# A change to a kernel

A Trainium2 kernel in raw Bass. Each change is traced through the code before it is run; then its result is given, and at the end why.

## The inputs

From the reference program:

~~~python
kernel_name = 'mk_gnn_preln_d2_gnn_r8_d3d61d'
~~~

The reference program's inputs, by name, type and shape:

~~~text
x: float32 [1250, 1024]
src: int32 [20000]
dst: int32 [20000]
edge_weight: float32 [20000]
L0_gnn_wenc: float32 [500, 1024]
L0_gnn_benc: float32 [500]
L0_gnn_wdec: float32 [1024, 500]
L0_gnn_bdec: float32 [1024]
L0_gnn_conv_weight: float32 [500, 500]
L0_gnn_lin_weight: float32 [500, 500]
L1_gnn_W: float32 [1024, 1024]
L1_gnn_b: float32 [1024]
~~~

## The kernel

This version passes the check below. Parts that the changes do not touch are left out, as marked.

~~~python
from contextlib import ExitStack
import concourse.bass as bass
from concourse import mybir
ALU = mybir.AluOpType
ACT = mybir.ActivationFunctionType
AX = mybir.AxisListType.X
F32 = mybir.dt.float32
F32R = mybir.dt.float32r
F16 = mybir.dt.float16
BF16 = mybir.dt.bfloat16
I32 = mybir.dt.int32
N = 1250
E = 20000
DIM = 1024
EMB = 500
PB = 125
NB = 10
FB = 4
KB = 8
NG = 5
GN = 250
# ... lines 22 to 29 left out
HW = NWIN // 2 + 1
# ... lines 31 to 33 left out
GSCALE = 1024.0
MAGIC = 12582912.0
CH = E // PB
NT = 1264
# ... lines 38 to 43 left out
R1 = 5984
RA = R1 + 13120
A_SLOT = 10016
RC = RA + NG * A_SLOT
RH = RC + 25024
H_SLOT = 8000
RW = RH + NG * H_SLOT
RZ = RW + 32000
Z_SLOT = 16000
RN = RZ + 2 * Z_SLOT
RX = RN + 4064
RG = RW + NB * 4096
RB = RG + NB * 4096
REND = 225152
QUART = 8192
UNIT = 2016
RFREE = R1 + 7 * QUART
# ... lines 61 to 65 left out
    def __init__(self, sem, events, by=1):
        self.sem = sem
        self.by = by
        self.events = list(events)
        self.values = {e: (i + 1) * by for i, e in enumerate(self.events)}
        self.n = 0
    def at(self, *event):
        return self.sem, self.values[event]
    def up(self, *event):
        assert self.events[self.n] == event, (self.events[self.n], event)
        self.n += 1
        return self.sem, self.by
class Steps:
    def __init__(self, sem):
        self.sem = sem
        self.n = 0
    def up(self):
        self.n += 1
        return self.sem, 1
    def now(self):
        return self.sem, self.n
def f32(ap):
    return ap.bitcast(F32)
def build(nc, x, src, dst, ew, dst_s, sd_rows, w_rows, wenc, benc, conv, lin, wdec, W, b, out):
    ctx = ExitStack()
    def sem(name):
        return ctx.enter_context(nc.semaphore(name))
    def signal(name, events, by=1):
        return Signal(sem(name), events, by)
    def at(name, offset, shape, dt):
        return nc.alloc_sbuf_tensor_at(name, shape, dt, offset=SBUF0 + offset)
# ... lines 97 to 115 left out
    stats = small("stats", [128, NB, 2, 6], F32, 4)
    mv = small("mv", [128, NB, 2], F32, 4)
    col = {name: small(name, [128, NB], F32, 4) for name in
# ... lines 119 to 135 left out
    CT = at("CT", RH - NB * 2 * NT, [128, NB, NT], F16)
# ... lines 137 to 139 left out
    hlo, hhi = ([h_all[:, g, i] for g in range(NG)] for i in range(2))
# ... lines 141 to 167 left out
    lnlo = at("lnlo", RZ + Z_SLOT, [128, FB, EMB], F32R)
    lnhi = at("lnhi", RZ + Z_SLOT + 8000, [128, FB, EMB], F32R)
    h2hi = at("h2hi", RW, [128, NB, EMB], F32R)
    h2lo = at("h2lo", RW + 20000, [128, NB, EMB], F32R)
# ... lines 172 to 190 stand in the diff
    RQ = RFREE + 3 * UNIT
    raw_at = {"B11": R1, "B22": R1 + QUART, "B12": R1 + 2 * QUART, "B21": R1 + 3 * QUART, "S1": R1 + 4 * QUART,
              "S6": R1 + 5 * QUART, "S7": R1 + 6 * QUART}
    B32 = {name: at(f"{name}_32", o, [128, 4, 512], F32) for name, o in raw_at.items()}
# ... lines 195 to 218 left out
    ps_all = ctx.enter_context(nc.psum_tensor("ps", [128, 8, 512], F32))
    ps = [ps_all[:, i, :] for i in range(8)]
# ... lines 221 to 238 left out
    assert [i for h in hots for i in h] == list(range(NBATCH))
    turn_at = {2: 2, 3: 2, 4: 6, 5: 7, 6: 9, 7: 10, 8: 13, 9: 14}
# ... lines 241 to 247 stand in the diff
    before8 = {item: SEQ[n - 8] if n >= 8 else None for n, item in enumerate(SEQ)}
    def turn_bank(k, h):
        return 5 - h if k in (1, 3, 5) else 6 + h
    AGGS = ((0, 1), (2,), (3, 4))
    agg_of = [p for p, gs in enumerate(AGGS) for _ in gs]
    def agg_bank(p, fo):
        return (p * FB + fo) % 6
    def agg_put(g, fo):
        n0 = GN * (g - AGGS[agg_of[g]][0])
        return ps[agg_bank(agg_of[g], fo)][0:PB, n0:n0 + GN]
    A_CUT = (5, 5, 8, 5, 5)
    def A_part(g, q):
        return slice(A_CUT[g], NB) if q else slice(0, A_CUT[g])
    def A_hi(g, q):
        return Ahi_mid[q][:, :, :] if g == 2 else Ahi[:, g - AGGS[agg_of[g]][0], A_part(g, q), :]
    A_FIRST = [(g, q) for q in (0, 1) for g in AGGS[0]]
# ... lines 264 to 271 stand in the diff
    KC = [(k, c) for k in range(NB) for c in range(2)]
    d_d5 = signal("d_d5", [()], 16)
# ... lines 274 to 281 left out
    d_wd = signal("d_wd", [()], 16)
    d_c = signal("d_c", one(NB + 1), 16)
    d_ct = signal("d_ct", one(NB), 16)
    d_x1 = [signal(f"d_x1_{k}", [("x",), ("away",), ("biased",)], 16) for k in range(NB)]
# ... lines 286 to 311 left out
    def whi_ok(f, h):
        return whi_p.at(f, h) if (f, h) in whi_p.values else whi_a.at(f, 0)
    wlo_ok = signal("wlo_ok", one(FB))
# ... lines 315 to 321 stand in the diff
    parts_ok = signal("parts_ok", [()])
    got_sum = signal("got_sum", [()])
    flag_ok = signal("flag_ok", [()])
    hot_ok = signal("hot_ok", one(NBATCH))
# ... lines 326 to 328 left out
    cvlo_ok = signal("cvlo_ok", one(2))
    lnhi_ok = signal("lnhi_ok", [()])
    lnlo_ok = signal("lnlo_ok", [()])
    conv_done = signal("conv_done", one(NB))
# ... lines 333 to 360 stand in the diff
    glo_v = signal("glo_v", [(NB - 1, c) for c in range(2)])
    u_done = signal("u_done", [e[1:] for e in SEQ if e[0] == "u"])
    u_put = signal("u_put", [e[1:] for e in SEQ if e[0] == "u"])
    bias_ok = signal("bias_ok", one(NB))
# ... lines 365 to 367 left out
    W_SEQ = [e[1:] for e in SEQ if e[0] == "w"]
# ... lines 369 to 391 left out
    vs, As, gs = Steps(sem("vector_step")), Steps(sem("scalar_step")), Steps(sem("general_step"))
    def sync(q):
# ... lines 394 to 434 left out
        for k in range(NB):
            q.wait_ge(*diagC.at(k))
# ... lines 437 to 443 stand in the diff
        q.dma_start(bb[0:PB, :], b.to_broadcast([PB, DIM])).then_inc(*d_bb.up())
        q.wait_ge(*va_ok.at(NB - 1))
# ... lines 446 to 452 left out
        with q.If(general > 0):
            for k in range(NB):
# ... lines 455 to 461 stand in the diff
            q.dma_start(B32[name][:, :, :], W[int(name[1]) - 1, int(name[2]) - 1]).then_inc(*load.up())
        for k in range(NB):
            q.wait_ge(*bias_ok.at(k))
            q.dma_start(x1_d[k], x1[0:PB, k, :]).then_inc(*d_x1[k].up("away"))
# ... lines 466 to 471 left out
        for k in range(NB):
            q.wait_ge(*d_x1[k].at("away"))
            q.dma_start(x1b[0:PB, k, :], x1_d[k]).then_inc(*d_x1[k].up("biased"))
        for u in range(NG):
            for m, half, c in FINAL:
                k, cs = 2 * u + half, slice(512 * c, 512 * c + 512)
# ... lines 478 to 491 left out
    def gpsimd(p):
# ... lines 493 to 508 left out
        for f, h in whi_p.events:
            ks = slice(4 * h, 4 * h + 4)
            p.wait_ge(*d_we[f].at())
            p.tensor_copy(wehi[f][:, ks, :], we32[f][:, ks, :]).then_inc(*whi_p.up(f, h))
# ... lines 513 to 516 left out
        with p.If(general > 0):
# ... lines 518 to 520 left out
            p.iota(gi_d[0:PB, :], [[1, N]], base=0, channel_multiplier=0, allow_small_or_imprecise_dtypes=True
                   ).then_inc(*g_made.up(0))
# ... lines 523 to 540 stand in the diff
            one_of, other, op = {5: ((0, 0), (0, 1), ALU.add), 2: ((1, 0), (1, 1), ALU.add), 1: ((0, 0), (1, 1), ALU.add),
                                 6: ((1, 0), (0, 0), ALU.subtract), 7: ((0, 1), (1, 1), ALU.subtract)}[m]
            if u:
                p.wait_ge(*w_done.at(u - 1, m))
            p.tensor_tensor(S32[m][:, :, :], quarter(u, *one_of), quarter(u, *other), op).then_inc(*S_ok.up(u, m))
        def row_lo(u, m):
            i = {3: 0, 4: 1}.get(m)
            of = S32[m][:, :, :] if i is None else quarter(u, i, i)
            o_ap = Slo[m][:, :, :] if i is None else Ulo[u][:, 4 * i:4 * i + 4, i * PB:i * PB + PB]
            p.wait_ge(*Shi_ok.at(u, m))
            p.tensor_tensor(o_ap, of, f32(Shi[W_SEQ.index((u, m)) % 6][:, :, :]), ALU.subtract).then_inc(*Slo_ok.up(u, m))
# ... lines 552 to 571 left out
    def scalar(a):
# ... lines 573 to 594 left out
        def z_relu(k, h):
            kw = dict(scale=col["rstd"][0:PB, k:k + 1], bias=col["nb"][0:PB, k:k + 1])
            part = xn[k % NXN][0:PB, 512 * h:512 * h + 512]
            a.wait_ge(*norm_ok.at(norm_of[k]))
            a.activation(part, part, ACT.Relu, **kw).then_inc(*relu_a.up(k, h))
# ... lines 600 to 607 left out
        def enc_sigmoid(s):
            g, f = SLOTS[s][1:]
            a.wait_ge(*enc_done.at(g, f))
# ... lines 611 to 618 stand in the diff
            bank = 3 + u % 3
            v = ps[bank][0:PB, 0:500].rearrange("p (w x l a) -> p x a w l", w=WD, x=2, l=WD, a=NB)
            g, d0 = divmod(u * 25, GN)
# ... lines 622 to 625 left out
        def conv_evac_hi(k):
            a.wait_ge(*conv_done.at(k))
            a.activation(h2hi[0:PB, k, :], ps[(NE + k) % 3][0:PB, 0:EMB], ACT.Copy).then_inc(*h2hi_ok.up(k))
# ... lines 629 to 636 left out
        for s, slot in enumerate(SLOTS):
# ... lines 638 to 652 left out
            half = (len(done) + 1) // 2
# ... lines 654 to 681 left out
            if s in (17, 18):
                js = slice(2 * s - 34, 2 * s - 32)
                a.wait_ge(*d_cv.at())
                a.activation(cvhi[:, js, :], cv32[:, js, :], ACT.Copy).then_inc(*cvhi_ok.up(s - 17))
            if s == 19:
                a.wait_ge(*d_lin.at())
                a.activation(lnhi[:, :, :], ln32[:, :, :], ACT.Copy).then_inc(*lnhi_ok.up())
            if slot[0] == "conv":
                conv_evac_hi(slot[1])
        def split_A(g, q):
# ... lines 692 to 694 left out
                a.wait_ge(*conv_done.at(NB - 1))
            if g > 2:
# ... lines 697 to 706 stand in the diff
                a.wait_ge(*deg_a.at(k - 2))
            a.activation(vjunk[0:PB, :], C[0:PB, k, :], ACT.Copy, accum_out=col["deg"][0:PB, k:k + 1]
# ... lines 709 to 711 left out
        for k in range(0, NB, 2):
            degree(k)
# ... lines 714 to 745 stand in the diff
            a.activation(U_all[:, us[0]:us[-1] + 1, k, :],
                         ps[bank8["u", p, k]][:, 0:len(us) * GN].rearrange("p (g n) -> p g n", n=GN), ACT.Copy
                         ).then_inc(*u_put.up(p, k))
        def W_hi(m):
# ... lines 750 to 753 left out
            if ORDER.index(m) < 5:
                for k in range(2 * ORDER.index(m), 2 * ORDER.index(m) + 2):
                    a.wait_ge(*d_x1[k].at("away"))
            a.activation(Bhi[m][:, :, :], B32[B_OF[m]][:, :, :], ACT.Copy).then_inc(*Bhi_ok.up(m))
        def row_hi(u, m):
# ... lines 759 to 761 left out
            if m in (3, 4):
                i = m - 3
                a.wait_ge(*u_put.at(u // 2, KB - 1))
                of = U32[u][:, 4 * i:4 * i + 4, i * PB:i * PB + PB]
            else:
                a.wait_ge(*S_ok.at(u, m))
                of = S32[m][:, :, :]
# ... lines 769 to 789 left out
        for i in range(2):
            cs = slice(256 * i, 256 * i + 256)
            a.wait_ge(*half_ok.at(i))
            a.dma_start(out[k * PB + 120:(k + 1) * PB, cs], x1b[120:PB, k, cs]).then_inc(*d_side.up(i))
    def vector(v):
# ... lines 795 to 816 left out
        def with_eps(c0, c1, scale=1.0):
            return v.tensor_scalar(col["ve"][0:PB, c0:c1], mv[0:PB, c0:c1, 1], scale, EPS, ALU.mult, ALU.add)
        def norm_step(n):
            c0, c1 = NORMS[n]
            cs = slice(c0, c1)
# ... lines 822 to 854 left out
        def z_lo(k, hs=(0, 1)):
            g, i = divmod(k, 2)
            for h in hs:
                o_ap = zlo[g % 2][:, 4 * h:4 * h + 4, i * PB:i * PB + PB]
# ... lines 859 to 896 left out
        def edge_keys():
            src_i = sdw[0:HW, :, 0, :]
            K = [k[0:HW] for k in kf]
# ... lines 900 to 920 left out
            v.tensor_reduce(got[0:HW, :], K[5].rearrange("p a e -> p (a e)"), AX, ALU.add).then_inc(*key_ok.up("got"))
        def edge_weights():
            K = [k[0:HW] for k in kf]
# ... lines 924 to 927 left out
            v.tensor_tensor(K[0], ww[0:HW], kb[0:HW, 2], ALU.subtract).then_inc(*vs.up())
            v.wait_ge(*vs.now())
            v.tensor_copy(kb[0:HW, 3], K[0]).then_inc(*vs.up())
            v.wait_ge(*vs.now())
# ... lines 932 to 939 stand in the diff
        norm_stats(1)
        norm_step(0)
# ... lines 942 to 1001 left out
        with v.If(general > 0):
# ... lines 1003 to 1022 left out
            for k in range(NB):
# ... lines 1024 to 1048 left out
                for half in range(2):
# ... lines 1050 to 1053 left out
                    v.tensor_copy(g_clt[0:PB, 5 * half:5 * half + 5, :], view[:, 0:5, :]).then_inc(*g_take.up(k, f"turn{half}"))
# ... lines 1055 to 1062 left out
            last_lo()
        def split_A(g, q):
# ... lines 1065 to 1074 stand in the diff
            v.wait_ge(*diagC.at(k))
            v.tensor_reduce(col["deg"][0:PB, k:k + 1], C[0:PB, k, :], AX, ALU.add).then_inc(*deg_v.up(k))
        y, t, t2, deg = (col[name][0:PB, :] for name in ("ry", "rt", "rt2", "dr"))
        v.wait_ge(*deg_a.at(NB - 2))
        v.wait_ge(*deg_v.at(NB - 1))
        v.tensor_tensor(deg, col["deg"][0:PB, :], col["degx"][0:PB, :], ALU.add).then_inc(*dr_ok.up())
        v.wait_ge(*sq_ok.at())
        v.reciprocal(y, col["sq"][0:PB, :]).then_inc(*vs.up())
        v.wait_ge(*vs.now())
        v.tensor_tensor(t, y, y, ALU.mult).then_inc(*vs.up())
        v.wait_ge(*vs.now())
        v.tensor_tensor(t2, t, deg, ALU.mult).then_inc(*vs.up())
        v.wait_ge(*vs.now())
        v.tensor_scalar(t, t2, -0.5, 1.5, ALU.mult, ALU.add).then_inc(*vs.up())
        v.wait_ge(*vs.now())
        v.tensor_tensor(col["dinv"][0:PB, :], t, y, ALU.mult).then_inc(*dinv_ok.up())
# ... lines 1091 to 1100 stand in the diff
                for k in range(3 * fo, min(NB, 3 * fo + 3)):
                    if k:
# ... lines 1103 to 1112 stand in the diff
            v.tensor_scalar(col["dr"][0:PB, :], col["dinv"][0:PB, :], GSCALE, None, ALU.mult).then_inc(*gs.up())
            for j in range(3):
                v.wait_ge(*gs.now())
                ins = v.tensor_copy(dq[0:PB, :, j], col["dr"][0:PB, :])
                if j < 2:
                    ins.then_inc(*gs.up())
                    v.wait_ge(*gs.now())
                    v.tensor_tensor(col["dr"][0:PB, :], col["dr"][0:PB, :], dq[0:PB, :, j], ALU.subtract).then_inc(*gs.up())
# ... lines 1121 to 1126 left out
            v.tensor_scalar(col["vx"][0:PB, :], col["dr"][0:PB, :], 1.0 / GSCALE, None, ALU.mult).then_inc(*gs.up())
            v.wait_ge(*gs.now())
        v.wait_ge(*va_ok.at(NB - 1))
        v.tensor_tensor(col["vx"][0:PB, :], col["va"][0:PB, :], col["vx"][0:PB, :], ALU.add).then_inc(*vs.up())
# ... lines 1131 to 1149 stand in the diff
            if n == 1:
                v.tensor_tensor(t, y, y, ALU.mult).then_inc(*vs.up())
            if n == 2:
                v.tensor_tensor(t2, t, var, ALU.mult).then_inc(*vs.up())
            if n == 3:
                v.tensor_scalar(t, t2, -0.5, 1.5, ALU.mult, ALU.add).then_inc(*vs.up())
# ... lines 1156 to 1193 stand in the diff
        v.wait_ge(*dsc_ready)
        for k in range(NB):
            v.wait_ge(*(glo_p.at(k, 1) if k < NB - 1 else glo_v.at(k, 1)))
            v.scalar_tensor_tensor(x1[0:PB, k, :], bb[0:PB, :], col["vb"][0:PB, k:k + 1], x1[0:PB, k, :], ALU.mult, ALU.add
                                   ).then_inc(*bias_ok.up(k))
        v.tensor_scalar(col["dr"][0:PB, :], col["dsc"][0:PB, :], -1.0, None, ALU.mult).then_inc(*vs.up())
        minus_ready = vs.now()
        def W_sum(m, o, one_of, other, op):
            v.tensor_tensor(B32[o][:, :, :], B32[one_of][:, :, :], B32[other][:, :, :], op).then_inc(*Bsum_ok.up(m))
# ... lines 1203 to 1241 left out
    def tensor(t):
        def mm(o_ap, lhsT, rhs, start, stop):
            return t.matmul(o_ap, lhsT, rhs, start=start, stop=stop)
# ... lines 1245 to 1268 left out
        def enc(s, ws):
            g, f = SLOTS[s][1:]
            i = g % 2
            o_ap = slot_bank(s)[0:PB, 0:GN]
# ... lines 1273 to 1325 left out
        def conv_block(s, ws):
# ... lines 1327 to 1332 left out
            for j in range(FB):
                L, H = hlo[g][0:PB, j, n0:n0 + PB], hhi[g][0:PB, j, n0:n0 + PB]
# ... lines 1335 to 1348 left out
        def adj_window(w):
# ... lines 1350 to 1357 left out
            S, bank = s_hot[r][:, q, :, g], ps[3 + u % 3]
# ... lines 1359 to 1407 left out
        def count_again():
# ... lines 1409 to 1412 left out
            for k in range(NB):
# ... lines 1414 to 1433 left out
                for half in range(2):
# ... lines 1435 to 1437 left out
                    ins.then_inc(*g_sums.up(k, f"turn{half}"))
        def agg_sums(step, fo):
            n = len(AGGS[step])
            return ps[agg_bank(step, fo)][0:PB, 0:n * GN].rearrange("p (g n) -> p g n", n=GN)
# ... lines 1442 to 1448 stand in the diff
                t.wait_ge(*A_put.at(NU - 1))
            o_ap, fs = agg_sums(step, fo), slice(fo * PB, fo * PB + PB)
# ... lines 1451 to 1453 left out
            for j in range(FB):
                H, L = h_all[0:PB, gs, 1, j, :], h_all[0:PB, gs, 0, j, :]
# ... lines 1456 to 1460 left out
        def agg_edges(step, fo):
            o_ap, fs = agg_sums(step, fo), slice(fo * PB, fo * PB + PB)
            g0, last = AGGS[step][0], AGGS[step][-1]
            for k in range(NB):
                hi, lo = h2hi[0:PB, k, fs], h2lo[0:PB, k, fs]
                H = Ahi_mid[k // 8][0:PB, k % 8:k % 8 + 1, :] if step == 1 else Ahi[0:PB, :, k, :]
                L = A_lo[0:PB, g0:last + 1, k * GN:(k + 1) * GN]
# ... lines 1468 to 1481 left out
        def degrees_extra():
            t.wait_ge(*g_dq.at())
            for k in range(NB):
                i = k % 2
                t.wait_ge(*clt_in[i].at("v", k))
                for d in range(NB):
# ... lines 1488 to 1518 stand in the diff
        def u_mm(k, bank, p, d):
            us = PAIRS[p]
            o_ap, ct = bank[:, 0:len(us) * GN], CT[0:PB, d, us[0] * GN:(us[-1] + 1) * GN]
            ks = slice(k * 128, (k + 1) * 128)
# ... lines 1523 to 1525 left out
            if p == 0:
                t.wait_ge(*(glo_p.at(d, 1) if d < NB - 1 else glo_v.at(d, 1)))
# ... lines 1528 to 1540 left out
        def u_group(p, extra):
# ... lines 1542 to 1552 left out
            for k in range(KB):
                bank = bank_of(("u", p, k))
# ... lines 1555 to 1559 left out
        def w_product(u, m):
            o_ap = bank_of(("w", u, m))[0:PB, 0:512]
            H = Shi[W_SEQ.index((u, m)) % 6]
            i = {3: 0, 4: 1}.get(m)
            L = Slo[m] if i is None else Ulo[u][:, 4 * i:4 * i + 4, i * PB:i * PB + PB]
# ... lines 1565 to 1577 left out
        def last_product(u, m):
            H, L = Shi[W_SEQ.index((u, m)) % 6], Slo[m]
# ... lines 1580 to 1584 left out
            for i, done in enumerate((half_done, w_done)):
                cs, bank = slice(256 * i, 256 * i + 256), banks[i]
# ... lines 1587 to 1629 left out
def _layout(x, src, dst, edge_weight, L0_gnn_wenc, L0_gnn_benc, L0_gnn_wdec, L0_gnn_bdec, L0_gnn_conv_weight,
            L0_gnn_lin_weight, L1_gnn_W, L1_gnn_b):
    import numpy as np
    x, src, dst, ew, wenc, benc, wdec, bdec, conv, lin, W, b = (np.asarray(a) for a in (
# ... lines 1634 to 1642 left out
    wd = np.zeros((128, FB, DIM), wdec.dtype)
    wd[:PB] = wdec.T.reshape(FB, PB, DIM).transpose(1, 0, 2)
    wd[PB, 0] = bdec
    laid = {
# ... lines 1647 to 1650 left out
        "w_rows": windows(ew, 0),
        "wenc": wenc.reshape(FB, PB, KB, 128).transpose(0, 3, 2, 1),
# ... lines 1653 to 1659 stand in the diff
    return {name: np.ascontiguousarray(laid[name]) for name in _INS}
def kernel(**inputs):
# ... lines 1662 to 1673 left out
~~~

## The check

Each version is built for the chip and then run in the instruction-level simulator with its race detector on. The run must end, and the outputs must be finite and agree with the reference within bounds. A version can fail by a data race, a semaphore race, a deadlock, NaN or inf, wrong values, a read of memory that it has not written, or a refusal by the build. The simulator fills memory that was never written with NaN and refuses most reads of bytes that still belong to an earlier tile.

## Change 1, to the kernel above

~~~diff
--- before.py
+++ after.py
@@ -172,19 +172,27 @@
     Ahi = at("Ahi", RX, [128, 2, NB, GN], F32R)
     Ahi_mid = [at("Ahi_mid_0", RZ + 8000, [128, 8, GN], F32R), at("Ahi_mid_1", RN, [128, 2, GN], F32R)]
     assert RN + 2000 <= RX
-    oulo = [at("oulo_0", R1, [128, FB, GN], F32R)] + hlo[:NG - 1]
-    ouhi = [at("ouhi_0", R1 + 4000, [128, FB, GN], F32R)] + hhi[:NG - 1]
-    wd32 = at("wd32", RA, [128, FB, DIM], F32)
-    wdlo = at("wdlo", RA, [128, FB, DIM], F32R)
-    wdhi = [at(f"wdhi_{j}", o, [128, DIM], F32R) for j, o in enumerate(
-        [RA + 16384 + j * 4096 for j in range(3)] + [RH + 4 * H_SLOT])]
-    assert 16384 + 3 * 4096 <= 3 * A_SLOT
+    ou = [at(f"ou_{g}", RH + g * H_SLOT, [128, FB, GN], F32) for g in range(NG)]
+    oulo = [at(f"oulo_{g}", RH + g * H_SLOT, [128, FB, GN], F32R) for g in range(NG)]
+    oS = [at(f"oS_{g}", RH + g * H_SLOT + 4000, [128, 4, 2, PB], F32) for g in range(NG)]
+    oSlo = [at(f"oSlo_{g}", RH + g * H_SLOT + 4000, [128, 4, 2, PB], F32R) for g in range(NG)]
+    ohi = [at(f"ohi_{g}", RG + g * 8192, [128, 7, 2, PB], F32R) for g in range(NG)]
+    V = [at(f"V_{i}", RA + 40960 + i * 2048, [128, 512], F32) for i in range(2)]
+    V5 = [at(f"V5_{i}", RA + 45056 + i * 2048, [128, 512], F32) for i in range(2)]
+    assert RG + 7000 <= RZ + Z_SLOT and RA + 49152 <= RH - NB * 2 * NT
+    wd32 = at("wd32", RA, [128, 4, 2, 512], F32)
+    D_AT = {1: RA, 5: RA + 4096, 2: RA + 8192, 3: RA + 12288, 7: RA + 16384, 6: RA + 20480, 4: RA + 24576}
+    DHI_AT = {1: R1, 2: R1 + 4096, 6: R1 + 8192, 5: RA + 28672, 7: RA + 32768, 3: RA + 36864, 4: RB + 4096}
+    D32 = {1: wd32[:, 0], 5: wd32[:, 1], 2: wd32[:, 2], 3: wd32[:, 3]}
+    D32.update({m: at(f"D32_{m}", D_AT[m], [128, 2, 512], F32)[:, :, :] for m in (7, 6, 4)})
+    Dlo = {m: at(f"Dlo_{m}", o, [128, 2, 512], F32R) for m, o in D_AT.items()}
+    Dhi = {m: at(f"Dhi_{m}", o, [128, 2, 512], F32R) for m, o in DHI_AT.items()}
+    assert RA + 28672 <= RA + 3 * A_SLOT and RA + 40960 <= RFREE and R1 + 12288 <= RA
     x1 = at("x1", RW, [128, NB, DIM], F32)
     ghi = [at(f"ghi_{i}", RG + i * 4096, [128, DIM], F16) for i in range(NB)]
     glo = [at(f"glo_{i}", RG + i * 4096 + 2048, [128, DIM], F16) for i in range(NB)]
     bb = at("bb", RB, [128, DIM], F32)
-    t32o = [RB + 4096, RB + 6144, R1 + 8192, R1 + 10240]
-    t32 = [at(f"t32_{i}", t32o[i], [128, 512], F32) for i in range(4)]
+    t32 = [at(f"t32_{i}", RH + i * 2048, [128, 512], F32) for i in range(3)]
     U_all = at("U_all", RH, [128, NG, KB, GN], F32)
     U_lo = at("U_lo", RH, [128, NG, KB, GN], F32R)
     U32, Ulo = ([a[:, u] for u in range(NG)] for a in (U_all, U_lo))
@@ -241,7 +249,12 @@
     V_SUMS = (0, 1, 2, 4, 7)
     def windows_of(i):
         return range(i * BATCH, min(NWIN, (i + 1) * BATCH))
-    WD_AT = ((0, 1), (2,), (3,), ())
+    D_ORDER = (1, 6, 2, 5, 3, 7, 4)
+    D_OP = {1: 0, 2: 1, 4: 2, 5: 3, 6: 4, 7: 5, 3: 6}
+    D_BANKS = (7, 0, 1, 6, 2, 3, 4, 5)
+    D_READ = {1: "x11a", 6: "V", 2: "x11b", 5: "V5", 3: "x12", 7: "x22", 4: "x21b"}
+    def op_part(m):
+        return 0 if D_OP[m] < 2 else min(D_OP[m], 3) - 1
     PAIRS = ((0, 1), (2, 3), (4,))
     SEQ = [("u", p, k) for p in range(len(PAIRS)) for k in range(KB)] + [("w", u, m) for u in range(NG) for m in ORDER]
     bank8 = {item: (2 + n) % 8 for n, item in enumerate(SEQ)}
@@ -264,8 +277,16 @@
     AGG = [(p, fo, gs, [(2, fo)] if p == 0 and fo < 2 else
             [(g, fo) for g in AGGS[2]] if p == 1 and fo < 2 else [])
            for p, gs in enumerate(AGGS) for fo in range(FB)]
-    def dec_bank(k, c):
-        return (2 * k + c) % 6
+    def dec_bank(g, m):
+        return D_BANKS[(7 * g + D_ORDER.index(m)) % 8]
+    def op_view(g, i, quarters, sums):
+        return (quarters[g][0:PB, 0:FB, 0:PB], quarters[g][0:PB, 2:FB, PB:2 * PB], sums[g][0:PB])[i]
+    def op_of(g, i):
+        return op_view(g, i, ou, oS)
+    def op_low(g, i):
+        return op_view(g, i, oulo, oSlo)
+    def op_high(g, i):
+        return (ohi[g][0:PB, 0:2].rearrange("p a j n -> p (a j) n"), ohi[g][0:PB, 2], ohi[g][0:PB, 3:7])[i]
     def one(n):
         return [(i,) for i in range(n)]
     GF = [(g, f) for g in range(NG) for f in range(FB)]
@@ -315,7 +336,6 @@
     enc_done = signal("enc_done", GF)
     hhi_ok = signal("hhi_ok", GF)
     hlo_ok = signal("hlo_ok", GF)
-    one_row = signal("one_row", one(4))
     key_ok = signal("key_ok", [("s",), ("key",), ("got",), ("w",)])
     key_turn = signal("key_turn", one(2))
     edge_ok = signal("edge_ok", [()])
@@ -333,28 +353,38 @@
     h2hi_ok = signal("h2hi_ok", one(NB))
     h2lo_ok = signal("h2lo_ok", one(NB))
     settled = signal("settled", [()])
-    one_row0 = signal("one_row0", [()])
     diagC = signal("diagC", one(NB))
     A_PARTS = [(g, q) for gs in AGGS for q in (0, 1) for g in gs]
     ahi_ok = signal("ahi_ok", A_PARTS)
     alo_ok = signal("alo_ok", A_PARTS)
     agg_done = signal("agg_done", [(p, fo) for p in range(len(AGGS)) for fo in range(FB)])
     OU_PARTS = [(g, fo) for gs in AGGS for fo in range(FB) for g in gs]
-    ouhi_ok = signal("ouhi_ok", OU_PARTS)
-    oulo_ok = signal("oulo_ok", OU_PARTS)
+    ou_ok = signal("ou_ok", OU_PARTS)
+    oS_ok = signal("oS_ok", one(NG))
+    ones_ok = signal("ones_ok", one(NG))
+    OP_PARTS = [(g, i) for g in range(NG) for i in range(3)]
+    ohi_ok = signal("ohi_ok", OP_PARTS)
+    olo_v = signal("olo_v", OP_PARTS[:9])
+    olo_p = signal("olo_p", OP_PARTS[9:])
+    ps_step = Steps(sem("pool_step"))
     deg_a = signal("deg_a", [(k,) for k in range(0, NB, 2)])
     deg_v = signal("deg_v", [(k,) for k in range(1, NB, 2)])
     dr_ok = signal("dr_ok", [()])
     sq_ok = signal("sq_ok", [()])
     dinv_ok = signal("dinv_ok", [()])
     va_ok = signal("va_ok", one(NB))
-    wdhi_ok = signal("wdhi_ok", one(FB))
-    wdlo_ok = signal("wdlo_ok", one(FB))
-    dec_done = signal("dec_done", KC)
-    x1_ok = signal("x1_ok", KC)
-    ve_ok = signal("ve_ok", one(NB))
-    sqk_ok = signal("sqk_ok", one(NB))
-    nb2_ok = signal("nb2_ok", one(NB))
+    dsum_ok = signal("dsum_ok", [(7,), (5,), (6,), (4,)])
+    dhi_ok = signal("dhi_ok", [(1,), (2,), (6,), (5,), (3,), (7,), (4,)])
+    dlo_v = signal("dlo_v", [(1,), (2,), (6,), (3,), (7,), (4,)])
+    dlo_p = signal("dlo_p", [(5,)])
+    GM = [(g, m) for g in range(NG) for m in D_ORDER]
+    dec_done = signal("dec_done", GM)
+    add_ok = signal("add_ok", [(g, what) for g in range(NG) for what in ("V", "x11a", "x11b", "V5", "x12", "x21a", "x22", "x21b")])
+    kept_ok = signal("kept_ok", one(NG))
+    side_ok = signal("side_ok", [(g, what) for g in range(NG) for what in ("x21", "x12", "x22")])
+    ve_ok = signal("ve_ok", one(NG))
+    sqk_ok = signal("sqk_ok", one(NG))
+    nb2_ok = signal("nb2_ok", one(NG))
     ghi_ok = signal("ghi_ok", one(NB))
     t32_ok = signal("t32_ok", KC)
     glo_p = signal("glo_p", [(k, c) for k in range(NB - 1) for c in range(2)])
@@ -437,7 +467,7 @@
             q.dma_start(c_d.ap()[k * PB:(k + 1) * PB, :], C[0:PB, k, :]).then_inc(*d_c.up(k))
         q.dma_start(c_d.ap()[N:NT + 1, :], C[0:NT + 1 - N, 0, :]).then_inc(*d_c.up(NB))
         q.wait_ge(*agg_done.at(0, FB - 1))
-        q.dma_start(wd32[:, :, :], wdec).then_inc(*d_wd.up())
+        q.dma_start(wd32[:, :, :, :], wdec).then_inc(*d_wd.up())
         q.wait_ge(*agg_done.at(len(AGGS) - 1, FB - 1))
         for k in range(NB):
             q.dma_start(x1[:, k, :], x[k]).then_inc(*d_x1[k].up("x"))
@@ -455,7 +485,7 @@
                 if k >= 2:
                     q.wait_ge(*clt_used.at("v", k - 2))
                 load_clt(k % 2, "v", k)
-        q.wait_ge(*dec_done.at(NB - 1, 1))
+        q.wait_ge(*dec_done.at(NG - 1, D_ORDER[-1]))
         q.wait_ge(*glo_p.at(NB - 2, 1))
         q.wait_ge(*glo_v.at(NB - 1, 1))
         for name, load in d_B.items():
@@ -523,18 +553,82 @@
             p.memset(gz[0:PB, :], 0.0).then_inc(*g_made.up(1))
         p.wait_ge(*win_done.at(NWIN - 1))
         p.wait_ge(*settled.at())
-        p.memset(f32(ouhi[0][:, 0, :]), 1.0).then_inc(*one_row0.up())
         p.wait_ge(*A_put.at(NU - 1))
         p.wait_ge(*made_v.at("loops"))
         for k in range(NB):
             d_ap = C[0:PB, k, k * PB:(k + 1) * PB]
             p.tensor_tensor(d_ap, d_ap, loops[0:PB, 0:PB], ALU.add).then_inc(*diagC.up(k))
-        for k in range(NB - 1):
+        def op_sums(g):
+            A11, A12, A21, A22 = (ou[g][0:PB, 2 * j:2 * j + 2, i * PB:i * PB + PB] for i in range(2) for j in range(2))
+            S1, S2, S3, S4 = (oS[g][0:PB, i] for i in range(4))
+            p.wait_ge(*ou_ok.at(g, FB - 1))
+            p.tensor_tensor(S1, A21, A22, ALU.add).then_inc(*ps_step.up())
+            first = ps_step.now()
+            p.tensor_tensor(S3, A11, A21, ALU.subtract)
+            p.wait_ge(*first)
+            p.tensor_tensor(S2, S1, A11, ALU.subtract).then_inc(*ps_step.up())
+            p.wait_ge(*ps_step.now())
+            p.tensor_tensor(S4, A12, S2, ALU.subtract).then_inc(*oS_ok.up(g))
+        def op_ones(g):
+            p.memset(f32(ohi[g][:, 0, 0, :]), 1.0)
+            p.memset(f32(ohi[g][:, 3, 0, :]), 1.0).then_inc(*ones_ok.up(g))
+        def op_lo(g, i):
+            p.wait_ge(*ohi_ok.at(g, i))
+            p.tensor_tensor(op_low(g, i), op_of(g, i), f32(op_high(g, i)), ALU.subtract).then_inc(*olo_p.up(g, i))
+        def wd_sum(m, one_of, other):
+            p.tensor_tensor(D32[m][0:PB + 1], one_of[0:PB + 1], other[0:PB + 1], ALU.subtract).then_inc(*dsum_ok.up(m))
+        def wd_lo(m):
+            p.wait_ge(*dhi_ok.at(m))
+            p.tensor_tensor(Dlo[m][0:PB + 1], D32[m][0:PB + 1], f32(Dhi[m][0:PB + 1]), ALU.subtract).then_inc(*dlo_p.up(m))
+        def gather_lo(k):
             for c in range(2):
                 p.wait_ge(*t32_ok.at(k, c))
                 cs = slice(512 * c, 512 * c + 512)
-                p.tensor_tensor(glo[k][0:PB, cs], t32[(2 * k + c) % 4][0:PB, :], ghi[k][0:PB, cs], ALU.subtract
+                p.tensor_tensor(glo[k][0:PB, cs], t32[(2 * k + c) % 3][0:PB, :], ghi[k][0:PB, cs], ALU.subtract
                                 ).then_inc(*glo_p.up(k, c))
+        op_sums(0)
+        op_sums(1)
+        p.wait_ge(*agg_done.at(1, FB - 1))
+        op_ones(0)
+        p.wait_ge(*d_wd.at())
+        B11, B12, B21, B22 = (wd32[:, i] for i in range(4))
+        wd_sum(7, B22, B12)
+        p.wait_ge(*dsum_ok.at(7))
+        wd_sum(5, B12, B11)
+        p.wait_ge(*dsum_ok.at(5))
+        wd_sum(6, B22, D32[5])
+        p.wait_ge(*dsum_ok.at(6))
+        wd_sum(4, B21, D32[6])
+        op_sums(2)
+        p.wait_ge(*agg_done.at(2, 0))
+        op_ones(1)
+        op_ones(2)
+        p.wait_ge(*agg_done.at(2, FB - 1))
+        op_ones(3)
+        op_ones(4)
+        wd_lo(5)
+        def side_add(g, what, of, after):
+            k, c = 2 * g + int(what[1]) - 1, int(what[2]) - 1
+            r = x1[0:PB, k, 512 * c:512 * c + 512]
+            p.wait_ge(*add_ok.at(g, after))
+            if what == "x21":
+                p.wait_ge(*d_x1[k].at("x"))
+            p.tensor_tensor(r, r, of[g % 2][0:PB, :], ALU.add).then_inc(*side_ok.up(g, what))
+        for g in range(NG):
+            side_add(g, "x21", V, "V")
+            if g < 2:
+                op_sums(g + 3)
+            else:
+                gather_lo((0, 2, 4)[g - 2])
+            side_add(g, "x12", V5, "x12")
+            side_add(g, "x22", V5, "x22")
+            if g < 2:
+                for i in range(3):
+                    op_lo(g + 3, i)
+            elif g < NG - 1:
+                gather_lo((1, 3)[g - 2])
+        for k in range(5, NB - 1):
+            gather_lo(k)
         def quarter(u, i, j):
             return U32[u][:, 4 * j:4 * j + 4, i * PB:i * PB + PB]
         def row_sum(u, m):
@@ -611,8 +705,6 @@
             if s == 0:
                 a.wait_ge(*d_be.at())
             a.activation(h32[g][0:PB, f, :], ps[s % 3][0:PB, 0:GN], ACT.Sigmoid, bias=benc_t[0:PB, f:f + 1])
-            if f == 0 and g < NG - 1:
-                a.wait_ge(*one_row.at(g))
             a.activation(hhi[g][0:PB, f, :], ps[s % 3][0:PB, 0:GN], ACT.Sigmoid, bias=benc_t[0:PB, f:f + 1]
                          ).then_inc(*hhi_ok.up(g, f))
         def adj_evac(u):
@@ -697,10 +789,27 @@
                 a.wait_ge(*agg_done.at(0, FB - 1))
             a.activation(A_hi(g, q)[0:PB], A32[g][0:PB, A_part(g, q), :], ACT.Copy).then_inc(*ahi_ok.up(g, q))
         def agg_evac(g, fo):
-            if (g, fo) == (0, 0):
-                a.wait_ge(*one_row0.at())
             a.wait_ge(*agg_done.at(agg_of[g], fo))
-            a.activation(ouhi[g][0:PB, fo, :], agg_put(g, fo), ACT.Copy).then_inc(*ouhi_ok.up(g, fo))
+            a.activation(ou[g][0:PB, fo, :], agg_put(g, fo), ACT.Copy).then_inc(*ou_ok.up(g, fo))
+        def op_hi(g):
+            a.wait_ge(*ones_ok.at(g))
+            a.wait_ge(*oS_ok.at(g))
+            for i in range(3):
+                a.activation(op_high(g, i), op_of(g, i), ACT.Copy).then_inc(*ohi_ok.up(g, i))
+        def keep_product(g):
+            if g >= 2:
+                a.wait_ge(*side_ok.at(g - 2, "x21"))
+                a.wait_ge(*add_ok.at(g - 2, "V5"))
+            a.wait_ge(*dec_done.at(g, 1))
+            a.activation(V[g % 2][0:PB, :], ps[dec_bank(g, 1)][0:PB, 0:512], ACT.Copy).then_inc(*kept_ok.up(g))
+        def wd_hi(m):
+            if m in (1, 2, 3):
+                a.wait_ge(*d_wd.at())
+            else:
+                a.wait_ge(*dsum_ok.at(m))
+            if m == 1:
+                a.wait_ge(*va_ok.at(NB - 1))
+            a.activation(Dhi[m][0:PB + 1], D32[m][0:PB + 1], ACT.Copy).then_inc(*dhi_ok.up(m))
         def degree(k):
             a.wait_ge(*diagC.at(k))
             if k >= 2:
@@ -714,32 +823,49 @@
         a.wait_ge(*dr_ok.at())
         a.activation(col["sq"][0:PB, :], col["dr"][0:PB, :], ACT.Sqrt).then_inc(*sq_ok.up())
         for step, fo, groups, parts in AGG:
+            if (step, fo) == (2, FB - 1):
+                a.wait_ge(*agg_done.at(step, fo))
+                wd_hi(5)
+                wd_hi(3)
+                keep_product(0)
+                wd_hi(7)
+                wd_hi(4)
             for n in groups:
                 agg_evac(n, fo)
             for part in parts:
                 split_A(*part)
-            if step == 2:
+            if (step, fo) == (1, FB - 1):
+                wd_hi(1)
+                wd_hi(2)
+                op_hi(0)
+            if step == 2 and fo < 2:
                 if fo == 0:
-                    a.wait_ge(*d_wd.at())
-                for j in WD_AT[fo]:
-                    a.activation(wdhi[j][:, :], wd32[:, j, :], ACT.Copy).then_inc(*wdhi_ok.up(j))
-        def norm2_root(k):
-            a.wait_ge(*ve_ok.at(k))
-            a.activation(col["sq"][0:PB, k:k + 1], col["ve"][0:PB, k:k + 1], ACT.Sqrt).then_inc(*sqk_ok.up(k))
+                    wd_hi(6)
+                op_hi(fo + 1)
+        def norm2_root(g):
+            ks = slice(2 * g, 2 * g + 2)
+            a.wait_ge(*ve_ok.at(g))
+            a.activation(col["sq"][0:PB, ks], col["ve"][0:PB, ks], ACT.Sqrt).then_inc(*sqk_ok.up(g))
         def norm2_apply(k):
             kw = dict(scale=col["sc2"][0:PB, k:k + 1], bias=col["nb2"][0:PB, k:k + 1])
-            a.wait_ge(*nb2_ok.at(k))
+            a.wait_ge(*nb2_ok.at(k // 2))
             a.activation(ghi[k][0:PB, :], x1[0:PB, k, :], ACT.Relu, **kw).then_inc(*ghi_ok.up(k))
             for c in range(2):
-                if k >= 2:
-                    a.wait_ge(*glo_p.at(k - 2, c))
-                a.activation(t32[(2 * k + c) % 4][0:PB, :], x1[0:PB, k, 512 * c:512 * c + 512], ACT.Relu, **kw
+                n = 2 * k + c
+                if n >= 3:
+                    a.wait_ge(*glo_p.at(*KC[n - 3]))
+                a.activation(t32[n % 3][0:PB, :], x1[0:PB, k, 512 * c:512 * c + 512], ACT.Relu, **kw
                              ).then_inc(*t32_ok.up(k, c))
-        for k in range(NB):
-            norm2_root(k)
-            if k > 0:
-                norm2_apply(k - 1)
-        norm2_apply(NB - 1)
+        op_hi(3)
+        keep_product(1)
+        for g in range(NG):
+            if g == 1:
+                op_hi(4)
+            norm2_root(g)
+            norm2_apply(2 * g)
+            if g + 2 < NG:
+                keep_product(g + 2)
+            norm2_apply(2 * g + 1)
         def u_evac(p, k):
             us = PAIRS[p]
             a.wait_ge(*u_done.at(p, k))
@@ -932,8 +1058,6 @@
             v.tensor_tensor(K[2], K[0], kb[0:HW, 3], ALU.subtract).then_inc(*vs.up())
             v.wait_ge(*vs.now())
             v.tensor_copy(kb[0:HW, 4], K[2]).then_inc(*key_ok.up("w"))
-        for g in range(NG - 1):
-            v.memset(f32(hhi[g][:, 0, :]), 1.0).then_inc(*one_row.up(g))
         v.wait_ge(*d_d5.at())
         v.tensor_copy(d16[0:5, :], d5[0:5, :]).then_inc(*d16_ok.up())
         norm_stats(0)
@@ -1065,10 +1189,13 @@
             v.wait_ge(*ahi_ok.at(g, q))
             v.tensor_tensor(Alo[g][0:PB, A_part(g, q), :], A32[g][0:PB, A_part(g, q), :], f32(A_hi(g, q)[0:PB]),
                             ALU.subtract).then_inc(*alo_ok.up(g, q))
-        def agg_evac(g, fo):
-            v.wait_ge(*ouhi_ok.at(AGGS[agg_of[g]][-1], fo))
-            v.tensor_tensor(oulo[g][0:PB, fo, :], agg_put(g, fo), f32(ouhi[g][0:PB, fo, :]), ALU.subtract
-                            ).then_inc(*oulo_ok.up(g, fo))
+        def op_lo(g):
+            for i in range(3):
+                v.wait_ge(*ohi_ok.at(g, i))
+                v.tensor_tensor(op_low(g, i), op_of(g, i), f32(op_high(g, i)), ALU.subtract).then_inc(*olo_v.up(g, i))
+        def wd_lo(m):
+            v.wait_ge(*dhi_ok.at(m))
+            v.tensor_tensor(Dlo[m][0:PB + 1], D32[m][0:PB + 1], f32(Dhi[m][0:PB + 1]), ALU.subtract).then_inc(*dlo_v.up(m))
         for part in A_FIRST:
             split_A(*part)
         for k in range(1, NB, 2):
@@ -1091,10 +1218,18 @@
         v.wait_ge(*dinv_ok.at())
         v.tensor_scalar(col["dsc"][0:PB, :], col["dinv"][0:PB, :], 1.0 / GSCALE, None, ALU.mult).then_inc(*vs.up())
         for step, fo, groups, parts in AGG:
-            for n in groups:
-                agg_evac(n, fo)
             for part in parts:
                 split_A(*part)
+            if (step, fo) == (1, FB - 1):
+                v.wait_ge(*dsum_ok.at(5))
+                wd_lo(1)
+                v.wait_ge(*dsum_ok.at(4))
+                wd_lo(2)
+                op_lo(0)
+            if step == 2 and fo < 2:
+                if fo == 0:
+                    wd_lo(6)
+                op_lo(fo + 1)
             if step == 0:
                 if fo == 0:
                     v.wait_ge(*d_drow.at())
@@ -1103,10 +1238,6 @@
                         v.wait_ge(*va_ok.at(k - 1))
                     v.tensor_tensor_reduce(vjunk[0:PB, :], C[0:PB, k, :], dinv_row[0:PB, :], 1.0, 0.0, ALU.mult, ALU.add,
                                            col["va"][0:PB, k:k + 1]).then_inc(*va_ok.up(k))
-            if step == 2:
-                for j in WD_AT[fo]:
-                    v.wait_ge(*wdhi_ok.at(j))
-                    v.tensor_tensor(wdlo[:, j, :], wd32[:, j, :], f32(wdhi[j][:, :]), ALU.subtract).then_inc(*wdlo_ok.up(j))
         dsc_ready = vs.now()
         with v.If(general > 0):
             v.memset(ps[7][0:PB, 0:32], 0.0).then_inc(*gs.up())
@@ -1131,19 +1262,45 @@
         v.wait_ge(*vs.now())
         v.tensor_tensor(col["vb"][0:PB, :], col["vx"][0:PB, :], col["dinv"][0:PB, :], ALU.mult).then_inc(*vs.up())
         vb_ready = vs.now()
-        def residual(k, c):
+        def add_product(g, m, what):
+            k, c = 2 * g + int(what[1]) - 1, int(what[2]) - 1
             r = x1[0:PB, k, 512 * c:512 * c + 512]
-            v.wait_ge(*d_x1[k].at("x"))
-            v.wait_ge(*dec_done.at(k, c))
-            v.tensor_tensor(r, r, ps[dec_bank(k, c)][0:PB, 0:512], ALU.add).then_inc(*x1_ok.up(k, c))
-        def norm2_stats(k, c):
-            v.wait_ge(*x1_ok.at(k, c))
+            if what in ("x11b", "x21b"):
+                v.wait_ge(*add_ok.at(g, what[:3] + "a"))
+            elif what == "x21a":
+                v.wait_ge(*side_ok.at(g, "x21"))
+            else:
+                v.wait_ge(*d_x1[k].at("x"))
+            v.wait_ge(*dec_done.at(g, m))
+            v.tensor_tensor(r, r, ps[dec_bank(g, m)][0:PB, 0:512], ALU.add).then_inc(*add_ok.up(g, what))
+        def shared_sum(g):
+            v.wait_ge(*kept_ok.at(g))
+            v.wait_ge(*dec_done.at(g, 6))
+            v.tensor_tensor(V[g % 2][0:PB, :], V[g % 2][0:PB, :], ps[dec_bank(g, 6)][0:PB, 0:512], ALU.add
+                            ).then_inc(*add_ok.up(g, "V"))
+        def right_sum(g):
+            if g >= 2:
+                v.wait_ge(*side_ok.at(g - 2, "x22"))
+            v.wait_ge(*add_ok.at(g, "V"))
+            v.wait_ge(*dec_done.at(g, 5))
+            v.tensor_tensor(V5[g % 2][0:PB, :], V[g % 2][0:PB, :], ps[dec_bank(g, 5)][0:PB, 0:512], ALU.add
+                            ).then_inc(*add_ok.up(g, "V5"))
+        def norm2_stats(g, half, c):
+            k = 2 * g + half
+            v.wait_ge(*{(0, 0): add_ok.at(g, "x11b"), (1, 0): add_ok.at(g, "x21b"), (0, 1): side_ok.at(g, "x12"),
+                        (1, 1): side_ok.at(g, "x22")}[half, c])
             return v.bn_stats(stats[0:PB, k, c, :], x1[0:PB, k, 512 * c:512 * c + 512])
-        def norm2_step(k, n):
-            ks = slice(k, k + 1)
+        def norm2_var(g):
+            v.wait_ge(*step_done[0])
+            v.bn_aggr(mv[0:PB, 2 * g, :], stats[0:PB, 2 * g].rearrange("p a s -> p (a s)"))
+            v.bn_aggr(mv[0:PB, 2 * g + 1, :], stats[0:PB, 2 * g + 1].rearrange("p a s -> p (a s)")).then_inc(*vs.up())
+            v.wait_ge(*vs.now())
+            with_eps(2 * g, 2 * g + 2).then_inc(*ve_ok.up(g))
+        def norm2_step(g, n):
+            ks = slice(2 * g, 2 * g + 2)
             y, t, t2, var, r, s2 = (col[name][0:PB, ks] for name in ("ry", "rt", "rt2", "ve", "rstd", "sc2"))
             if n == 0:
-                v.wait_ge(*sqk_ok.at(k))
+                v.wait_ge(*sqk_ok.at(g))
                 v.reciprocal(y, col["sq"][0:PB, ks]).then_inc(*vs.up())
             else:
                 v.wait_ge(*step_done[0])
@@ -1156,38 +1313,54 @@
             if n == 4:
                 v.tensor_tensor(r, t, y, ALU.mult).then_inc(*vs.up())
             if n == 5:
-                v.tensor_scalar(s2, r, col["dinv"][0:PB, ks], GSCALE, ALU.mult, ALU.mult).then_inc(*vs.up())
+                v.scalar_tensor_tensor(s2, r, GSCALE, col["dinv"][0:PB, ks], ALU.mult, ALU.mult).then_inc(*vs.up())
             if n == 6:
-                v.scalar_tensor_tensor(col["nb2"][0:PB, ks], mv[0:PB, k, 0:1], -1.0, s2, ALU.mult, ALU.mult
-                                       ).then_inc(*nb2_ok.up(k))
+                v.scalar_tensor_tensor(col["nb2"][0:PB, ks], mv[0:PB, ks, 0], -1.0, s2, ALU.mult, ALU.mult
+                                       ).then_inc(*nb2_ok.up(g))
             step_done[0] = vs.now()
         step_done = [None]
-        for k in range(NB):
-            residual(k, 0)
-            if k:
-                norm2_step(k - 1, 0)
-            residual(k, 1)
-            if k:
-                norm2_step(k - 1, 1)
-            norm2_stats(k, 0)
-            if k:
-                norm2_step(k - 1, 2)
-            norm2_stats(k, 1).then_inc(*vs.up())
-            stat_ready = vs.now()
-            if k:
-                for n in range(3, 7):
-                    norm2_step(k - 1, n)
-            v.wait_ge(*stat_ready)
-            v.bn_aggr(mv[0:PB, k, :], stats[0:PB, k].rearrange("p a s -> p (a s)")).then_inc(*vs.up())
-            v.wait_ge(*vs.now())
-            with_eps(k, k + 1).then_inc(*ve_ok.up(k))
+        def late_stats(g):
+            norm2_stats(g, 1, 0)
+            norm2_stats(g, 0, 1)
+            norm2_stats(g, 1, 1).then_inc(*vs.up())
+            step_done[0] = vs.now()
+        for g in range(NG):
+            if g == 0:
+                wd_lo(3)
+            else:
+                norm2_stats(g - 1, 1, 0)
+                norm2_stats(g - 1, 0, 1)
+            shared_sum(g)
+            add_product(g, 1, "x11a")
+            add_product(g, 2, "x11b")
+            if g == 0:
+                wd_lo(7)
+            else:
+                norm2_stats(g - 1, 1, 1).then_inc(*vs.up())
+                step_done[0] = vs.now()
+            right_sum(g)
+            if g == 0:
+                wd_lo(4)
+            else:
+                norm2_var(g - 1)
+            norm2_stats(g, 0, 0)
+            add_product(g, 3, "x12")
+            for n in range(4 if g else 0):
+                norm2_step(g - 1, n)
+            add_product(g, 7, "x21a")
+            add_product(g, 7, "x22")
+            for n in range(4, 7 if g else 4):
+                norm2_step(g - 1, n)
+            add_product(g, 4, "x21b")
+        late_stats(NG - 1)
+        norm2_var(NG - 1)
         for n in range(7):
-            norm2_step(NB - 1, n)
+            norm2_step(NG - 1, n)
         k = NB - 1
         for c in range(2):
             cs = slice(512 * c, 512 * c + 512)
             v.wait_ge(*t32_ok.at(k, c))
-            v.tensor_tensor(glo[k][0:PB, cs], t32[(2 * k + c) % 4][0:PB, :], ghi[k][0:PB, cs], ALU.subtract
+            v.tensor_tensor(glo[k][0:PB, cs], t32[(2 * k + c) % 3][0:PB, :], ghi[k][0:PB, cs], ALU.subtract
                             ).then_inc(*glo_v.up(k, c))
         v.wait_ge(*d_bb.at())
         v.wait_ge(*vb_ready)
@@ -1442,7 +1615,7 @@
         def agg_lin(step, fo):
             n = step * FB + fo
             if n >= 6:
-                t.wait_ge(*oulo_ok.at(AGGS[(n - 6) // FB][-1], (n - 6) % FB))
+                t.wait_ge(*ou_ok.at(AGGS[(n - 6) // FB][-1], (n - 6) % FB))
             elif n < 3:
                 t.wait_ge(*h2lo_ok.at(7 + n))
             else:
@@ -1488,31 +1661,40 @@
                     ins = mm(ps[7][0:PB, 3 * k:3 * k + 3], clt[i][0:PB, d, :], dq[0:PB, d, :], d == 0, d == NB - 1)
                 ins.then_inc(*clt_used.up("v", k))
         def decode():
-            for k in range(NB):
-                for c in range(2):
-                    m = 2 * k + c
-                    t.wait_ge(*(x1_ok.at(*KC[m - 6]) if m >= 6 else oulo_ok.at(*((2, m + 2) if m < 2 else (NG - 1, m - 2)))))
-                    g, i = divmod(k, 2)
-                    ns, cs = slice(i * PB, i * PB + PB), slice(512 * c, 512 * c + 512)
-                    o_ap = ps[dec_bank(k, c)][0:PB, 0:512]
-                    for j in range(FB):
-                        K = PB + 1 if j == 0 else PB
-                        H, L = ouhi[g][0:K, j, ns], oulo[g][0:PB, j, ns]
-                        if m == 0:
-                            t.wait_ge(*wdhi_ok.at(j))
-                        if c == 0 and i == 0:
-                            t.wait_ge(*oulo_ok.at(g, j))
-                        mm(o_ap, H, wdhi[j][0:K, cs], j == 0, False)
-                        if m == 0:
-                            t.wait_ge(*wdlo_ok.at(j))
-                        mm(o_ap, H, wdlo[0:K, j, cs], False, False)
-                        ins = mm(o_ap, L, wdhi[j][0:PB, cs], False, j == FB - 1)
-                    ins.then_inc(*dec_done.up(k, c))
+            for g in range(NG):
+                for m in D_ORDER:
+                    n = 7 * g + D_ORDER.index(m)
+                    if n >= 8:
+                        g0, i0 = divmod(n - 8, 7)
+                        t.wait_ge(*add_ok.at(g0, D_READ[D_ORDER[i0]]))
+                    elif n == 0:
+                        t.wait_ge(*ou_ok.at(2, FB - 1))
+                    elif n in (4, 7):
+                        t.wait_ge(*ou_ok.at(NG - 1, FB - 2 if n == 4 else FB - 1))
+                    o_ap = ps[dec_bank(g, m)][0:PB, 0:512]
+                    op, i = D_OP[m], op_part(m)
+                    q0, i0 = (0 if op == 0 else 2), (PB if op == 2 else 0)
+                    t.wait_ge(*ohi_ok.at(g, i))
+                    if g == 0:
+                        t.wait_ge(*dhi_ok.at(m))
+                    for j in range(2):
+                        K = PB + 1 if m in (1, 5) and j == 0 else PB
+                        mm(o_ap, ohi[g][0:K, op, j, :], Dhi[m][0:K, j, :], j == 0, False)
+                    t.wait_ge(*(olo_v if g < 3 else olo_p).at(g, i))
+                    for j in range(2):
+                        L = oulo[g][0:PB, q0 + j, i0:i0 + PB] if op < 3 else oSlo[g][0:PB, op - 3, j, :]
+                        mm(o_ap, L, Dhi[m][0:PB, j, :], False, False)
+                    if g == 0:
+                        t.wait_ge(*(dlo_v if (m,) in dlo_v.values else dlo_p).at(m))
+                    for j in range(2):
+                        K = PB + 1 if m in (1, 5) and j == 0 else PB
+                        ins = mm(o_ap, ohi[g][0:K, op, j, :], Dlo[m][0:K, j, :], False, j == 1)
+                    ins.then_inc(*dec_done.up(g, m))
         def bank_of(item):
             b4, bank = before8[item], bank8[item]
             if b4 is None:
-                if bank < 6:
-                    t.wait_ge(*x1_ok.at(*KC[18 + bank if bank < 2 else 12 + bank]))
+                g0, i0 = divmod(max(n for n in range(7 * NG) if D_BANKS[n % 8] == bank), 7)
+                t.wait_ge(*add_ok.at(g0, D_READ[D_ORDER[i0]]))
             else:
                 t.wait_ge(*(u_put.at(*b4[1:]) if b4[0] == "u" else last_term(*b4[1:])))
             return ps[bank]
@@ -1653,7 +1835,7 @@
         "benc": benc.reshape(FB, PB).T,
         "conv": pad_rows(conv.reshape(FB, PB, EMB).transpose(1, 0, 2), 0),
         "lin": pad_rows(lin.T.reshape(FB, PB, EMB).transpose(1, 0, 2), 0),
-        "wdec": wd,
+        "wdec": wd.reshape(128, 2, 2, 2, 512).transpose(0, 1, 3, 2, 4).reshape(128, 4, 2, 512),
         "W": W.T.reshape(2, 4, 128, 2, 512).transpose(0, 3, 2, 1, 4),
         "b": b.reshape(1, DIM),
     }
~~~

### Trace

1. Hunks in order.
- Layout: `ou`/`oulo` over `hlo`, `oS`/`oSlo` over `hhi`, `ohi` at RG, `V`, `V5`, `D32`/`Dlo`/`Dhi`, and `t32` cut from 4 buffers to 3 at RH.
- `D_ORDER`, `D_OP`, `D_BANKS`, `D_READ` replace `WD_AT`. `dec_bank` now spans 8 banks.
- Signals: `one_row` and `one_row0` go. `ou_ok`, `oS_ok`, `ones_ok`, `ohi_ok`, `olo_v`, `olo_p`, `dsum_ok`, `dhi_ok`, `dlo_*`, `add_ok`, `kept_ok`, `side_ok` come. `ve_ok`, `sqk_ok` and `nb2_ok` become per group.
- DMA: `wd32` shape, and the wait before the B loads.
- Pool: sums, ones, lows, `side_add`, and `gather_lo` interleaved with them.
- Scalar: `op_hi`, `keep_product`, `wd_hi`, regrouped norm loop.
- Vector: `op_lo`, `wd_lo`, seven-product adds, norm in pairs.
- Tensor: `agg_lin` wait, `decode`, `bank_of`. Host: `wdec` layout.

2. Addresses: R1=5984, RA=19104, RC=69184, RH=94208, RW=134208, RZ=166208, RG=175168, RN=198208, RX=202272, RB=216128. `ohi[0]` covers 175168 to 182168, over `Ahi_mid_0` (174208 to 182208). Its memset follows `p.wait_ge(*agg_done.at(1, FB - 1))`, the last reader. `ohi[1]` and `ohi[2]` cover lnlo/lnhi and follow `agg_done.at(2, 0)`. They need `agg_lin(2, 3)` issued before `agg_edges(2, 0)`, and that tensor order is left out. `ohi[3]` and `ohi[4]` lie over Ahi and follow `agg_done(2, 3)`. `Dhi[4]` ends at 224320, below REND 225152.

3. `Dhi[5]` at 47776 to 51872 overlaps A slot 3 (from 49152), which step 2 still reads. Scalar reaches `wd_hi(5)` only after `a.wait_ge(*agg_done.at(step, fo))` for (2,3), so this closes. `D7` at 35488 and `D4` at 43680 lie in A slots 1 and 2; the pool waits for `agg_done(1, 3)` first. V starts at 60064, written only after `dec_done(0, 1)`. The asserts hold: 68256 <= 68928, and 60064 <= RFREE 63328.

4. Arithmetic. D5=B12-B11, D6=B22-D5, D7=B22-B12, D4=B21-D6; S1=A21+A22, S2=S1-A11, S3=A11-A21, S4=A12-S2. V=P1+P6, x11=P1+P2, x21=V+P7+P4, x12=V5+P3, x22=V5+P7 with V5=V+P5. These are the Winograd sums with the sign of D4 consistent. Bias row 125 enters through ops 0 and 3 only, giving b_left, and b_left+(b_right-b_left). The host transpose gives [contraction half, column half], matching B11, B12, B21, B22. Values agree.

5. In-place lows: `Dlo[1]` overwrites B11 after `dsum_ok.at(5)`, and `Dlo[2]` overwrites B21 after `dsum_ok.at(4)`. `oulo` overwrites A11 only after `ohi_ok`, which follows `oS_ok`. Event orders match: dhi 1,2,6,5,3,7,4; dlo_v 1,2,6,3,7,4; dsum 7,5,6,4.

6. Banks: n=0..7 use 7,0,1,6,2,3,4,5. Agg items 6 and 7 used banks 0 and 1, closed by `ou_ok(2, 3)`. Items 8 to 10 used 2 to 4, closed by `ou_ok(4, 2)`; item 11 used bank 5, closed by `ou_ok(4, 3)`. Reuse at n>=8 waits on the last reader: m=7 on `x22`, m=1 on `x11a`, which follows `kept_ok`. Each vector add has at most one PSUM input, as the Trainium skill's PSUM page requires. On the `general` path bank 7 is also read by vector, but those lines are left out.

7. Buffers of the norm stage: `ghi[2g]` and `ghi[2g+1]` share `ohi[g]`'s bytes. `norm2_apply` waits for `nb2_ok(g)`, which follows `x21b` and so the group's last product. `t32` over `ou[0]`/`oS[0]` is protected the same way.

8. Waits on the pool queue against the scalar queue. Question: does the three-deep `t32` ring with the interleaved `gather_lo` always progress? Scalar runs, after the AGG loop, `op_hi(3)`, `keep_product(1)`, then for g=0: `norm2_root(0)`, `norm2_apply(0)`, `keep_product(2)`, `norm2_apply(1)`.
- k=0: n=0 and n=1, no wait.
- k=1: c=0 gives n=2, no wait. c=1 gives n=3, so `a.wait_ge(*glo_p.at(*KC[n - 3]))` waits for `glo_p(0, 0)`, value 1.

9. Who raises `glo_p`? Only `gather_lo`, on the pool. The pool loop:
- g=0: x21, `op_sums(3)`, x12, x22, then `op_lo(3, i)`, whose `ohi_ok(3, i)` scalar raised before its loop. Passes.
- g=1: x21, `op_sums(4)`, x12, x22, then `op_lo(4, i)`, starting `p.wait_ge(*ohi_ok.at(4, 0))`, value 13.
- g=2: x21, then `gather_lo((0, 2, 4)[0])`, the first gather of all.

So the first `glo_p` increment lies behind `ohi_ok` = 13 on the same queue.

10. Who raises `ohi_ok` to 13? Only `op_hi(4)` on scalar; `op_hi(0)` to `op_hi(3)` give 12. It stands under `if g == 1: op_hi(4)`, at the top of the second trip, behind `norm2_apply(2*g+1)` of trip 0. That call is the one held in step 8. The Trainium skill's PSUM page says that ScalarE and GpSimd queues are strict FIFO, so neither can skip its blocked instruction.

11. Could step 8 fail to be reached? `norm2_root(0)` needs `ve_ok(0)`, made by `norm2_var(0)` in vector's g=1 trip. That needs group 0's side sums (pool g=0), `kept_ok(1)` (before scalar's loop) and product (1, 5), whose inputs come from `op_hi(1)` and vector `op_lo(1)`. All are available. `nb2_ok(0)` follows in that vector trip, whose `x21a` needs only the pool's x21 of g=1. `keep_product(2)` needs V's readers of group 0 and `dec_done(2, 1)`, with lows from vector `op_lo(2)`; these are available too. Scalar therefore arrives at n=3 and stops.

12. The finding: scalar waits for `glo_p` >= 1, the pool waits for `ohi_ok` >= 13, and each increment stands behind the other's wait. Nothing else raises either semaphore, and input data does not alter the cycle. Group 4's product 1 also needs `ohi_ok`, so tensor and vector stop later as well. The unseen agg order and the general-path bank 7 are only possible faults, whereas the cycle holds on every schedule. The forecast is that the run does not end: a deadlock.

Verdict before the run: it deadlocks (chance of passing: 3 in 100).

### Result

The version deadlocked.

~~~text
DeadlockException: Deadlock detected!
simulate(): machine quiescent with 13 timeline(s) still parked — deadlock:
  Core 0: ACT waits for PL, PL waits for ACT.
  The program has branches, so an instruction said to be still to come may never run.
  Core 0: ACT is stuck at I-1353 (Activation, kernel.py:857): glo_p (Sem208) is 0 and must be >= 1. PL I-691 (TensorTensor, kernel.py:587) would add 1, but comes 5 instructions after I-682, where PL is stuck; 17 more instructions would add to it.
  Core 0: PL is stuck at I-682 (TensorTensor, kernel.py:577): ohi_ok (Sem185) is 12 and must be >= 13. ACT I-1356 (Activation, kernel.py:798) would add 1, but comes 2 instructions after I-1353, where ACT is stuck; 2 more instructions would add to it.
~~~

## Trying a fix

Steps 8 to 10 and 12 found this: ACT stands at `glo_p` 0 of 1, in `norm2_apply(1)`; PL stands at `ohi_ok` 12 of 13, in `op_lo(4, 0)`. `if g == 1:` is at fault: `op_hi(4)` must precede trip 0's `norm2_apply(1)` and follow `keep_product(1)`, which `op_sums(4)` needs.

~~~diff
--- before.py
+++ after.py
@@ -860,5 +860,5 @@
         keep_product(1)
         for g in range(NG):
-            if g == 1:
+            if g == 0:
                 op_hi(4)
             norm2_root(g)
~~~

`op_hi(4)` now waits only for `oS_ok(4)`, behind `add_ok(1, V)`, which needs `kept_ok(1)` but no norm root. The pool then reaches `gather_lo(0)`, since `keep_product(2)` precedes `norm2_apply(1)`. Later ring waits at n = 5, 7, 9, 11 and 13 each find their gather reachable, and the event orders are unchanged. The remaining risk is a race or wrong value behind the old stop, including left-out lines that reuse V, V5 or the banks. Chance of passing: 84 in 100.

The patched version passed the check.

The run confirms that the cycle is gone and that nothing behind it fails in the simulator; the patched version was not run on a chip. The patch cures the fault. It puts `norm2_root(0)` behind `oS_ok(4)` on ACT and otherwise keeps the change. "must precede" is too strong: `gather_lo(0)` ahead of `op_lo(4, i)` on Pool would also break the cycle. "waits only for `oS_ok(4)`" is false: `op_hi` first waits on `ones_ok`.

## Why change 1 failed

The rule that decides is that an engine's queue issues in program order, so an increment placed behind a wait comes only once that wait is met; where two such increments each stand behind the wait for the other, neither comes. It rests on the code's order and on the Trainium skill's PSUM page, which calls the ScalarE and GpSimd queues strict FIFO. Before the change, Pool's gather loop waited on `t32_ok` alone, with no other work between gathers. A chip would hang too by that rule (not run).

The trace in hindsight. The forecast was right, by the real cause; steps 8 to 10 decided it.

Step 11 is false in one phrase: `x21a` "needs only the pool's x21 of g=1". `add_product` also waits on `dec_done.at(g, m)`, here (1, 7); that product is available, so the conclusion stands. Step 12 gives a wrong reason for the later stops: vector is held at `norm2_step(1, 0)` on `sqk_ok(1)`, which scalar would raise after its blocked wait, and tensor is held at product (3, 4) on `add_ok(2, "x22")`, so group 4's product 1 is never reached. That vector and tensor stop is true.

Step 2 rested on left-out tensor order and step 6 left the general path's bank 7 open. Both stand unchanged in the patched version; its pass clears the first in the simulator only, and the bank only if its run took that branch.

To carry over. When a buffer ring is made shorter, or its consumer is interleaved with other work on an in-order queue, write out both engines' sequences up to each ring wait, and check that nothing ahead of the freeing instruction waits, directly or through a third engine, on something the blocked engine issues later.
